# A change to a kernel

A Trainium2 kernel in raw Bass. Each change is traced through the code before it is run; then its result is given, and at the end why.

## The inputs

The reference program's inputs, by name, type and shape:

~~~text
x: float32 [4, 512, 512]
ctx_1024: float32 [4, 512, 256]
g_xattn: float32 [2]
g_ffn: float32 [2]
L0_xattn_in_proj_w: float32 [512, 256]
L0_xattn_conv_w: float32 [512, 4]
L0_xattn_conv_b: float32 [512]
L0_xattn_x_proj_w: float32 [48, 512]
L0_xattn_dt_proj_w: float32 [512, 16]
L0_xattn_dt_proj_b: float32 [512]
L0_xattn_A_log: float32 [512, 16]
L0_xattn_D: float32 [512]
L0_ffn_gate_weight: float32 [16, 512]
L0_ffn_expert_bias: float32 [16]
L0_ffn_gate_proj: float32 [16, 256, 512]
L0_ffn_up_proj: float32 [16, 256, 512]
L0_ffn_down_proj: float32 [16, 512, 256]
L0_ffn_shared_gate: float32 [256, 512]
L0_ffn_shared_up: float32 [256, 512]
L0_ffn_shared_down: float32 [512, 256]
L1_xattn_in_proj_w: float32 [512, 256]
L1_xattn_conv_w: float32 [512, 1, 4]
L1_xattn_conv_b: float32 [512]
L1_xattn_x_proj_w: float32 [48, 512]
L1_xattn_dt_proj_w: float32 [512, 16]
L1_xattn_dt_proj_b: float32 [512]
L1_xattn_A_log: float32 [512, 16]
L1_xattn_D: float32 [512]
L1_ffn_base_w: float32 [512, 512]
L1_ffn_base_b: float32 [512]
L1_ffn_router_w: float32 [8, 512]
L1_ffn_router_b: float32 [8]
L1_ffn_lora_A: float32 [8, 512, 16]
L1_ffn_lora_B: float32 [8, 16, 512]
~~~

## The kernel

This version passes the check below. Parts that the changes do not touch are left out, as marked.

~~~python
from contextlib import ExitStack
import concourse.bass as bass
from concourse import mybir
F32 = mybir.dt.float32
I32 = mybir.dt.int32
U32 = mybir.dt.uint32
ALU = mybir.AluOpType
ACT = mybir.ActivationFunctionType
AX = mybir.AxisListType
P = 128
NB, L, D = 4, 512, 512
DM, NS, DR, DC = 256, 16, 16, 4
ET, QT, KC = D // P, L // P, DM // P
NT = NB * QT
NE, TOPK, NGRP, GKEEP, SCALING = 16, 4, 4, 2, 2.5
GSZ = NE // NGRP
INNER = 256
IT = INNER // P
TILE = 256
RT = TILE // P
# ... lines 21 to 23 left out
WGU = ET * INNER
# ... lines 25 to 28 left out
CHC = DC + 3 + NS
C_CB, C_DB, C_D, C_A = DC, DC + 1, DC + 2, DC + 3
# ... lines 31 to 35 left out
FIRST_B = NB + 1
# ... lines 37 to 39 left out
BLOCKS = [1 if k else RT for k in KINDS]
# ... lines 41 to 43 left out
PPR = 8
# ... lines 45 to 48 left out
def build(nc, t):
    with ExitStack() as ctx:
        def sb(name, shape, dt=F32):
            return ctx.enter_context(nc.sbuf_tensor(name, shape, dt))
        def sem(name):
            return ctx.enter_context(nc.semaphore(name))
        X = sb("x_res", [P, NT, D])
        Y = sb("y_scan", [P, NB, ET, L])
        DEL = sb("delta", [P, 2, ET, L])
        DU = sb("du", [P, 2, ET, L])
        DA = sb("decay", [P, 2, 2, L])
        W = sb("state", [P, 4, 2, L])
        BC = sb("bc_rows", [P, 4, 2, L])
        SW = sb("softplus_tmp", [P, ET, L])
        ZS = sb("z_gate", [P, QT, D])
        YSB = sb("expert_out", [P, RT, D])
        HB = sb("hidden", [P, 2, 2 * TILE])
        MW = sb("expert_w", [P, 2, WPK])
        CTX = sb("ctx_t", [P, KC, L])
        INW = sb("in_w", [P, KC, D])
        XPW = sb("xproj_w", [P, 2, ET, DR + 2 * NS])
        DTW = sb("dt_w", [DR + 2 * NS, D])
        CH = sb("chan", [P, 2, ET, CHC])
        AN = sb("neg_a", [P, 2, ET, NS])
        XDBL = sb("x_dbl", [DR + 2 * NS, L])
        ID = sb("ident", [P, P])
# ... lines 75 to 77 left out
        GW = sb("router_w", [P, ET, NE])
# ... lines 79 to 81 left out
        MV = sb("mean_var", [P, QT, 2])
        RS = sb("rstd", [P, QT])
        NBI = sb("neg_mean_rstd", [P, QT])
        SC = sb("scores", [P, QT, NE])
        RK = sb("rank", [P, NT, NE])
        CW = sb("route_w", [P, NT, NE])
        SEL = sb("selected", [P, NT, NE])
        SM = sb("small", [P, 8, QT * NE])
# ... lines 90 to 93 left out
        def flat(ap):
            return ap.rearrange("p a b -> p (a b)")
        ST = SM[:, 7, 0:QT * 6].rearrange("p (q s) -> p q s", s=6)
        XN, XNT = Y[:, 2], Y[:, 3]
        T1, T2 = flat(ZS[:, 0:2]), flat(ZS[:, 2:4])
        IDX = SEL[:, :, :].rearrange("p t e -> p (t e)")[:, 0:NCH].bitcast(I32)
        FREE = MW[:, 1, 4 * L:]
# ... lines 101 to 106 stand in the diff
        XST = flat(ZS[:, RT:QT]).rearrange("p (k r) -> p k r", k=ET)
        HT = HB[:, :, :].rearrange("p s (i r) -> p s i r", i=IT)
        GK = [W[:, 0:2].rearrange("p a b n -> p (a b) n"), W[:, 2:4].rearrange("p a b n -> p (a b) n"),
              DA[:, :, :, :].rearrange("p a b n -> p (a b) n"),
              MW[:, 1, 0:QT * D].rearrange("p (q n) -> p q n", q=QT)]
        BW = MW[:, 0, 0:ET * D].rearrange("p (k n) -> p k n", k=ET)
        LA = MW[:, 0, ET * D:ET * D + ET * MR].rearrange("p (k n) -> p k n", k=ET)
        LB = MW[:, 1, QT * D:QT * D + D]
        BB = SW[:, 0, :]
        DAS = [DA[:, 0], DA[:, 1]] + [
            MW[:, 1, a * 2 * L:(a + 1) * 2 * L].rearrange("p (m n) -> p m n", m=2) for a in range(2)]
        XN1, XNT1 = [DEL[:, 0], DEL[:, 1]], [DU[:, 0], DU[:, 1]]
        MID, MIDT = BC[:, 0, 0:1].rearrange("p a (q n) -> p (a q) n", q=QT), BC[:, 1, 0]
        PS = ctx.enter_context(nc.psum_tensor("banks", [P, 8, 512], F32))
        PRE = [PS[:, 4], PS[:, 5]]
        AUX = [PS[:, 6], PS[:, 7]]
        INDEX = PRE[1][:, 0:NCH]
        MIDL = [bank[:, 0:2 * MR].rearrange("p (q m) -> p q m", m=MR) for bank in (PRE[0], AUX[0])]
        XT = PS[:, 0:2].rearrange("p a (k r) -> p a k r", k=ET // 2)
        bc_d = nc.dram_tensor("bc_d", (STAGES, 2 * NS, L), F32, kind="Internal").ap()
        xn_d = nc.dram_tensor("xn_d", (NB * L, D), F32, kind="Internal").ap()
        ys_d = nc.dram_tensor("ys_d", (NCH * P, D), F32, kind="Internal").ap()
# ... lines 129 to 132 left out
        ld_chan, ld_proj, ld_small, ld_shared = sem("ld_chan"), sem("ld_proj"), sem("ld_small"), sem("ld_shared")
        ld_x = [sem(f"ld_x{b}") for b in range(NB)]
        ld_inw, ld_dtw, ld_ffn1 = sem("ld_inw"), sem("ld_dtw"), sem("ld_ffn1")
        ctx_in, bc_stored = sem("ctx_in"), sem("bc_stored")
        bc_in = [sem(f"bc_in{u}") for u in range(BODY)]
        xn_stored = sem("xn_stored")
        xs_in = [sem(f"xs_in{i}") for i in range(2)]
        tw_in = [sem(f"tw_in{i}") for i in range(2)]
        ys_stored, out_stored = sem("ys_stored"), sem("out_stored")
# ... lines 142 to 147 stand in the diff
        delta_ready, seed_ready, du_ready = sem("delta_ready"), sem("seed_ready"), sem("du_ready")
        da_ready, mulb_done, scan_done = sem("da_ready"), sem("mulb_done"), sem("scan_done")
        mulc_done, w_free, y_half, y4_ready = sem("mulc_done"), sem("w_free"), sem("y_half"), sem("y4_ready")
        var_ready, std_step, std_ready, zn_ready, zs_ready = sem("var_ready"), sem("std_step"), sem("std_ready"), sem("zn_ready"), sem("zs_ready")
        yg_done, yt_done, xacc = sem("yg_done"), sem("yt_done"), sem("xacc")
        xn_ready, xnt_done, xnt_ready = sem("xn_ready"), sem("xnt_done"), sem("xnt_ready")
        router_done, sc_ready, ranked = sem("router_done"), sem("sc_ready"), sem("ranked")
        counted, counts_read, slots_ready = sem("counted"), sem("counts_read"), sem("slots_ready")
        split_ready, placed, rowhot, chunkhot = sem("split_ready"), sem("placed"), sem("rowhot"), sem("chunkhot")
        indexed, index_ready = sem("indexed"), sem("index_ready")
        shgu_done, shsil_ready, shh_ready, shdown_done, shacc = (
            sem("shgu_done"), sem("shsil_ready"), sem("shh_ready"), sem("shdown_done"), sem("shacc"))
        xt_done, xst_ready, gu_done, sil_ready, h_ready = (
            sem("xt_done"), sem("xst_ready"), sem("gu_done"), sem("sil_ready"), sem("h_ready"))
        hg_ready, y_done, yev, dve_step = sem("hg_ready"), sem("y_done"), sem("yev"), sem("dve_step")
        combined, exp_ready, shift_ready = sem("combined"), sem("exp_ready"), sem("shift_ready")
        mid_done, midg_ready, midt_done, midt_ready, ffn_done, x_final = (
            sem("mid_done"), sem("midg_ready"), sem("midt_done"), sem("midt_ready"), sem("ffn_done"), sem("x_final"))
        def pre_bank(s, et):
            return PS[:, et] if s == 0 else PRE[et % 2]
        def dt_bank(s, et):
            return (PRE[0], AUX[0])[et % 2] if s == FIRST_B else pre_bank(s, et)
        def rows_of(j):
            if j % 2 == 0:
                return ZS[:, 0:RT]
            return Y[:, 3, 0:RT] if j < SWAP else CTX[:, :, :]
        def chunk_of(j):
            halves = sum(KINDS[:j])
            return RT * FULL + halves if KINDS[j] else RT * (j - halves)
        def expert_at(j):
            return chunk_of(j) - RT * FULL + FULL if KINDS[j] else chunk_of(j) // RT
        def out_bank(j, r):
# ... lines 180 to 185 stand in the diff
            return s % 2 if s < NB else s - NB
        def da_slots(s, turn):
            return 4 if s < FIRST_B else 2
        def place(s, i, c):
            if s < FIRST_B:
                k = i * HPT + c
                return k % NS, k // NS, k % BODY
            return i * BODY + c // 2, c % 2, c // 2
        def row_loads(s, i, c):
            if s < FIRST_B:
                return HPT * s + (i * HPT + c) // BODY + 1
            return HPT * FIRST_B + TURNS * (s - FIRST_B) + i + 1
        def drive(s):
            return PS[:, 2:4] if s < FIRST_B else PS[:, 6:8]
        def bcast2(row):
            return row.unsqueeze(1).to_broadcast([P, 2, L])
        block = ctx.enter_context(nc.Block())
        @block.sync
        def _(sp):
            def load_ctx(s):
# ... lines 206 to 208 left out
                sp.dma_start(CTX[:, :, :], t["ctxT"].rearrange("(k p) n -> p k n", p=P)[:, :, b * L:(b + 1) * L]
                             ).then_inc(ctx_in, 16)
            def load_layer_in(layer):
                if layer:
                    sp.wait_ge(inproj_done, ET * NB)
                sp.dma_start(INW[:, :, :], t[f"in_wT{layer}"].rearrange("(k p) n -> p k n", p=P)).then_inc(ld_inw, 16)
            def load_layer_dt(layer):
                if layer:
                    sp.wait_ge(dt_done, ET * NB)
                sp.dma_start(DTW[2 * NS:, :], t[f"dtT{layer}"]).then_inc(ld_dtw, 16)
# ... lines 219 to 225 left out
            def load_pair(s, i, u):
                if s == FIRST_B and i == 0:
# ... lines 228 to 231 left out
            def load_tile_w(j, slot):
                if j >= 2:
                    sp.wait_ge(y_done, DONE[j - 1])
                at = expert_at(j)
                e = sp.value_load(TE[0:1, at:at + 1], min_val=0, max_val=NE - 1)
                sp.dma_start(MW[:, slot, :], t["moe_w"][bass.ds(e, 1), :, :].rearrange("a p n -> p (a n)")
                             ).then_inc(tw_in[slot], 16)
            def store_tile(j):
                sp.wait_ge(yev, DONE[j + 1])
                at, n = chunk_of(j), BLOCKS[j]
                sp.dma_start(ys_c[:, at:at + n, :], YSB[:, 0:n, :]).then_inc(ys_stored, 16)
# ... lines 243 to 245 left out
            for layer in range(2):
                sp.dma_start(CH[:, layer], t[f"chan{layer}"].rearrange("(e p) n -> p e n", p=P)).then_inc(ld_chan, 16)
                sp.dma_start(XPW[:, layer], t[f"xprojT{layer}"].rearrange("(e p) n -> p e n", p=P)).then_inc(ld_proj, 16)
# ... lines 249 to 269 left out
            sp.wait_ge(bc_stored, 16 * FIRST_B)
# ... lines 271 to 281 left out
            def tile_turn(s, i):
                for u in range(BODY):
# ... lines 284 to 292 left out
                    if m == 0:
                        sp.wait_ge(scan_done, HS * FIRST_B + PRE_SCAN)
# ... lines 295 to 299 left out
            sp.wait_ge(bc_stored, 16 * (FIRST_B + 1))
# ... lines 301 to 323 left out
        def _(pool):
            pool.sem_inc(mulc_done, PRE_MULC)
            nc.gpsimd.memset(ID[:, :], 0.0).then_inc(masks, 1)
            nc.gpsimd.memset(ON[:, :], 1.0).then_inc(masks, 1)
            nc.gpsimd.memset(TRI[:, :, :], 1.0).then_inc(masks, 1)
            pool.wait_ge(masks, 3)
            nc.gpsimd.affine_select(out=ID[:, :], in_=ID[:, :], compare_op=ALU.not_equal, fill=1.0, base=0,
                                    pattern=[[-1, P]], channel_multiplier=1).then_inc(masks, 1)
            nc.gpsimd.affine_select(out=US[:, :], in_=ON[:, :], compare_op=ALU.is_gt, fill=0.0, base=0,
                                    pattern=[[1, P]], channel_multiplier=-1).then_inc(masks, 1)
            nc.gpsimd.affine_select(out=TRI[:, :, :], in_=TRI[:, :, :], compare_op=ALU.is_gt, fill=0.0, base=0,
                                    pattern=[[1, NE], [-1, NE]], channel_multiplier=0).then_inc(masks, 1)
# ... lines 336 to 345 left out
            def step_corr(s, h):
                pool.wait_ge(w1_ready, 4 * s if s <= FIRST_B else 4 * s - 2 + 2 * h)
                sw = two(SW, h)
                nc.gpsimd.tensor_tensor(sw, two(DEL[:, s % 2], h), sw, ALU.subtract).then_inc(corr_ready, 1)
# ... lines 350 to 369 left out
            def gather_rows(j):
# ... lines 371 to 374 left out
                for r in range(BLOCKS[j]):
                    at = chunk_of(j) + r
                    nc.gpsimd.indirect_dma_start(
                        out=rows_of(j)[:, r, :], out_offset=None, in_=xn_d,
                        in_offset=bass.IndirectOffsetOnAxis(ap=IDX[:, at:at + 1], axis=0)).then_inc(xs_in[j % 2], 16)
# ... lines 380 to 389 left out
            for s in range(FIRST_B, STAGES):
                for i in range(TURNS):
                    for c in range(HPT):
                        mul_c(s, i, c)
                        m = TPS * (s - FIRST_B) + i * BODY + c // 2
# ... lines 395 to 404 left out
            def add_bias(b):
# ... lines 406 to 408 left out
                nc.gpsimd.tensor_tensor(xr, xr, BB.unsqueeze(1).to_broadcast([P, QT, D]), ALU.add).then_inc(bias_added, 1)
# ... lines 410 to 423 left out
        def _(act):
            def conv_tap(s, pair):
                for et in (2 * pair, 2 * pair + 1):
                    conv_tap_one(s, et)
            def conv_tap_one(s, et):
# ... lines 429 to 441 stand in the diff
                if s:
                    act.wait_ge(bc_stored, 16 * s)
                    act.wait_ge(dt_done, ET * s)
                nc.scalar.activation(XDBL[:, :], PRE[0][0:DR + 2 * NS, :], ACT.Copy).then_inc(xdbl_ready, 1)
                act.wait_ge(xdbl_ready, s + 1)
                act.dma_start(bc_d[s], XDBL[0:2 * NS, :]).then_inc(bc_stored, 16)
            def step_abs(s, pair):
                for et in (2 * pair, 2 * pair + 1):
                    step_abs_one(s, et)
            def step_abs_one(s, et):
# ... lines 452 to 458 left out
                bias = CH[:, lay(s), et, C_DB:C_DB + 1]
                nc.scalar.activation(DEL[:, s % 2, et, :], dt_bank(s, et), ACT.Abs, bias=bias)
                nc.scalar.activation(Y[:, yslot(s), et, :], dt_bank(s, et), ACT.Relu, bias=bias).then_inc(dt_read, 1)
            def step_exp(s):
                act.wait_ge(dt_read, ET * (s + 1))
                dl, sw = flat(DEL[:, s % 2]), flat(SW[:, :, :])
                nc.scalar.activation(dl, dl, ACT.Exp, scale=-1.0).then_inc(e_ready, 2)
                if s:
                    act.wait_ge(e_ready, 2 * (s + 1))
                    act.wait_ge(delta_ready, 2 * s)
                    nc.scalar.activation(sw, dl, ACT.Identity, bias=1.0).then_inc(w1_ready, 2)
                    act.wait_ge(w1_ready, 4 * s - 2)
                    nc.scalar.activation(sw, sw, ACT.Identity, bias=NEG1[:, :]).then_inc(w1_ready, 2)
            def step_log(s):
                act.wait_ge(corr_ready, 2 * (s + 1))
                nc.scalar.activation(flat(DEL[:, s % 2]), flat(DEL[:, s % 2]), ACT.Ln, bias=1.0).then_inc(ln_ready, 2)
            def two(t, h):
                return flat(t[:, 2 * h:2 * h + 2])
            def exp_half(s, h):
                act.wait_ge(dt_read, ET * s + 2 * (h + 1))
                nc.scalar.activation(two(DEL[:, s % 2], h), two(DEL[:, s % 2], h), ACT.Exp, scale=-1.0).then_inc(e_ready, 1)
            def plus_half(s, h):
                act.wait_ge(e_ready, 2 * s + h + 1)
                act.wait_ge(delta_ready, 2 * s)
                nc.scalar.activation(two(SW, h), two(DEL[:, s % 2], h), ACT.Identity, bias=1.0).then_inc(w1_ready, 1)
            def minus_half(s, h):
                act.wait_ge(w1_ready, 4 * s - 3 + 2 * h)
                nc.scalar.activation(two(SW, h), two(SW, h), ACT.Identity, bias=NEG1[:, :]).then_inc(w1_ready, 1)
            def log_half(s, h):
                act.wait_ge(corr_ready, 2 * s + h + 1)
                nc.scalar.activation(two(DEL[:, s % 2], h), two(DEL[:, s % 2], h), ACT.Ln, bias=1.0).then_inc(ln_ready, 1)
# ... lines 490 to 492 left out
            def seed_half(s, h):
                act.wait_ge(relu_added, 2 * (s + 1))
                act.wait_ge(u_ready, ET * (s + 1))
                for et in (2 * h, 2 * h + 1):
                    ins = nc.scalar.activation(Y[:, yslot(s), et, :], DU[:, s % 2, et, :], ACT.Identity,
                                               scale=CH[:, lay(s), et, C_D:C_D + 1])
                ins.then_inc(seed_ready, 1)
            def z_gate(f):
                act.wait_ge(zn_ready, 2 * f + 1)
                b = f % NB
                for q in range(QT):
                    ins = nc.scalar.activation(ZS[:, q, :], X[:, b * QT + q, :], ACT.Silu, bias=NBI[:, q:q + 1],
                                               scale=RS[:, q:q + 1])
                ins.then_inc(zs_ready, 1)
            def norm(f, xn):
# ... lines 508 to 510 left out
                for q in range(QT):
                    nc.scalar.activation(xn[:, q, :], X[:, (f % NB) * QT + q, :], ACT.Identity, bias=NBI[:, q:q + 1],
                                         scale=RS[:, q:q + 1]).then_inc(xn_ready, 1)
# ... lines 514 to 519 left out
            def rstd_exp(v):
                act.wait_ge(std_step, v + 1)
                nc.scalar.activation(RS[:, :], RS[:, :], ACT.Exp, scale=-0.5).then_inc(std_ready, 1)
            def decay(s, i, c):
# ... lines 524 to 526 left out
                for m in range(2):
                    et = 2 * half + m
                    ins = nc.scalar.activation(DAS[c % n][:, m, 1:], DEL[:, s % 2, et, 1:], ACT.Exp,
                                               scale=AN[:, lay(s), et, state:state + 1])
                ins.then_inc(da_ready, 1)
            def keep_half(s):
                act.wait_ge(w_free, HS * s + NS + PRE_W)
                nc.scalar.activation(flat(Y[:, yslot(s), 0:2]), flat(PS[:, 0:2]), ACT.Copy).then_inc(y_half, 1)
            def mark_rows(n):
# ... lines 536 to 540 left out
                for c in range(PPR):
                    at = c % TOPK * NT + PPR // TOPK * n + c // TOPK
                    ins = nc.scalar.activation(hot[:, c, :], COUNT1, ACT.Abs, bias=NROW1[:, at:at + 1])
                ins.then_inc(placed, 1)
                act.wait_ge(placed, n + 1)
                for a in range(PPR // TOPK):
                    g = PPR // TOPK * n + a
                    own = flat(hot[:, TOPK * a:TOPK * a + TOPK, :])
                    ins = nc.scalar.activation(own, own, ACT.Relu, bias=ROWID[:, g:g + 1], scale=NROWID[:, g:g + 1])
                ins.then_inc(rowhot, 1)
            def norm_t(f, xnt, ks):
                for k in ks:
# ... lines 553 to 555 left out
                    nc.scalar.activation(xnt[:, k, :], AUX[k % 2], ACT.Copy).then_inc(xnt_ready, 1)
            def route_exp(f):
                act.wait_ge(router_done, f + 1)
                nc.scalar.activation(SC[:, :, :], AUX[0][:, 0:QT * NE].rearrange("p (q e) -> p q e", e=NE), ACT.Exp,
                                     scale=-1.0).then_inc(sc_ready, 1)
            def shared_tanh(b, it):
# ... lines 562 to 564 left out
                nc.scalar.activation(HB[:, it, :], AUX[0], ACT.Tanh, scale=0.5).then_inc(shsil_ready, 1)
            def tile_rows(j, h):
# ... lines 567 to 570 left out
                nc.scalar.activation(XST[:, 2 * h:2 * h + 2, 0:n], XT[:, h, :, 0:n], ACT.Copy).then_inc(xst_ready, 1)
            def tile_tanh(j, it):
# ... lines 573 to 576 left out
                nc.scalar.activation(HT[:, j % 2, it, 0:n], PS[:, it, 0:n], ACT.Tanh, scale=0.5).then_inc(sil_ready, 1)
            def tile_out(j):
                if j:
                    act.wait_ge(ys_stored, j * 16)
                for r in range(BLOCKS[j]):
                    act.wait_ge(y_done, DONE[j] + r + 1)
                    nc.scalar.activation(YSB[:, r, :], out_bank(j, r), ACT.Copy).then_inc(yev, 1)
# ... lines 584 to 586 left out
            nc.scalar.activation(TG[:, 2:3], TG[:, 2:3], ACT.Copy, scale=0.5).then_inc(tg_ready, 1)
            act.wait_ge(ld_chan, 32)
            for layer in range(2):
                nc.scalar.activation(AN[:, layer], CH[:, layer, :, C_A:C_A + NS], ACT.Exp).then_inc(a_ready, 1)
            act.wait_ge(a_ready, 2)
            nc.scalar.activation(AN[:, :, :, :], AN[:, :, :, :], ACT.Copy, scale=-1.0).then_inc(a_ready, 1)
            act.wait_ge(a_ready, 3)
# ... lines 594 to 599 stand in the diff
                step_abs(0, pair)
            step_exp(0)
            step_log(0)
            seed(0)
            for s in range(FIRST_B):
                f, p, g = s - 1, s + 1, s - 2
                act.wait_ge(delta_ready, 2 * (s + 1))
                for c in range(HPT):
                    decay(s, 0, c)
                    if c == 1:
                        conv_tap(p, 0)
                        if g >= 0:
# ... lines 612 to 622 stand in the diff
                        if i == 1 and c == 3:
                            x_dbl(p)
                        if i == 2 and c == 1:
                            step_abs(p, 0)
                        if i == 2 and c == 3:
                            keep_half(s)
# ... lines 629 to 634 stand in the diff
                    decay(s, TURNS - 1, c)
                    if c == 1 and f >= 0:
                        norm(f, XN)
                    if c == 3 and f >= 0:
                        norm_t(f, XNT, (0, 1))
                    if c == 4:
# ... lines 641 to 653 left out
            for c in range(HPT):
                decay(s, 1, c)
                if c == 1:
                    norm(f, XN)
                if c == 3:
                    norm_t(f, XNT, (0, 1))
                if c == 4:
# ... lines 661 to 667 stand in the diff
            keep_half(s)
            shared_tanh(f, 1)
            for c in range(HPT):
                mark_rows(c)
                decay(s, 2 + (c + 4) // HPT, (c + 4) % HPT)
                if c == 5:
# ... lines 674 to 681 left out
            act.wait_ge(w_free, HS * FIRST_B + PRE_W)
            nc.scalar.activation(flat(Y[:, 0, 2:4]), flat(PS[:, 0:2]), ACT.Copy).then_inc(y4_ready, 1)
            def tile_turn(s, i, prep):
                p = s + 1
                for u in range(BODY):
                    n = i * BODY + u
                    j = TPS * (s - FIRST_B) + n - 1
# ... lines 689 to 733 left out
            for s in range(FIRST_B, STAGES):
# ... lines 735 to 738 left out
            nc.scalar.activation(BB, BB, ACT.Copy, scale=TG[:, 3:4]).then_inc(bias_ready, 1)
            for b in range(NB + 1):
# ... lines 741 to 748 left out
                if l >= 0:
# ... lines 750 to 752 left out
                    nc.scalar.activation(MIDT, PRE[1], ACT.Copy).then_inc(midt_ready, 1)
# ... lines 754 to 757 left out
        @block.tensor
        def _(pe):
            def in_proj(s, pair):
                pe.wait_ge(ctx_in, 16 * (s + 1))
                pe.wait_ge(ld_inw, 16 * (lay(s) + 1))
                if s:
# ... lines 764 to 770 stand in the diff
                    mm.then_inc(inproj_done, 1)
            def in_one(s, et):
# ... lines 773 to 784 stand in the diff
                for et in ets:
                    pe.wait_ge(u_ready, ET * s + et + 1)
                    mm = nc.tensor.matmul(PRE[0][0:DR + 2 * NS, :], XPW[:, lay(s), et, :], DU[:, s % 2, et, :],
                                          start=(et == 0), stop=(et == ET - 1))
                if et == ET - 1:
                    mm.then_inc(xproj_done, 1)
            def dt_proj(s, pair):
                for et in (2 * pair, 2 * pair + 1):
                    dt_one(s, et)
            def dt_one(s, et):
                pe.wait_ge(xdbl_ready, s + 1)
                pe.wait_ge(ld_dtw, 16 * (lay(s) + 1))
                if s == FIRST_B and et == 1:
# ... lines 798 to 802 left out
            def sum_skip(s, half):
# ... lines 804 to 807 left out
                for m in range(2):
                    nc.tensor.matmul(PS[:, m], ID[:, :], Y[:, yslot(s), 2 * half + m, :], start=True, stop=True)
            def sum_state(s, i, c):
# ... lines 811 to 813 left out
                for m in range(2):
                    mm = nc.tensor.matmul(PS[:, m], ID[:, :], W[:, c % 4, m, :],
                                          start=False, stop=True, skip_group_check=True)
                mm.then_inc(w_free, 1)
            def y_transposes(f, y, lts):
                pe.wait_ge(yg_done, f + 1)
                for lt in lts:
                    if lt >= 2:
                        pe.wait_ge(xacc, QT * f + lt - 1)
                    for et in range(ET):
                        mm = nc.tensor.transpose(AUX[lt % 2][:, et * P:(et + 1) * P], y[:, et, lt * P:(lt + 1) * P], ID[:, :])
                    mm.then_inc(yt_done, 1)
            def norm_transposes(f, xn, ks):
                pe.wait_ge(xn_ready, QT * (f + 1))
                for k in ks:
                    if k >= 2:
                        pe.wait_ge(xnt_ready, ET * f + k - 1)
                    for q in range(QT):
                        mm = nc.tensor.transpose(AUX[k % 2][:, q * P:(q + 1) * P], xn[:, q, k * P:(k + 1) * P], ID[:, :])
                    mm.then_inc(xnt_done, 1)
            def route(f):
                pe.wait_ge(xnt_ready, ET * (f + 1))
                for q in range(QT):
                    for k in range(ET):
                        mm = nc.tensor.matmul(AUX[0][:, q * NE:(q + 1) * NE], XNT[:, k, q * P:(q + 1) * P], GW[:, k, :],
                                              start=(k == 0), stop=(k == ET - 1))
                mm.then_inc(router_done, 1)
            def shared_in(b, it):
# ... lines 842 to 846 left out
                for g in range(2):
                    for k in range(ET):
                        at = g * WGU + k * INNER + it * P
                        mm = nc.tensor.matmul(AUX[g], MW[:, 0, at:at + P], XNT[:, k, :], start=(k == 0), stop=(k == ET - 1))
                mm.then_inc(shgu_done, 1)
            def shared_out(b, qs):
                pe.wait_ge(shh_ready, IT * (b + 1))
                for q in qs:
                    for it in range(IT):
                        at = 2 * WGU + it * D
                        mm = nc.tensor.matmul(AUX[q % 2], HB[:, it, q * P:(q + 1) * P], MW[:, 0, at:at + D],
                                              start=(it == 0), stop=(it == IT - 1))
                    mm.then_inc(shdown_done, 1)
            def tile_transposes(j, h):
# ... lines 861 to 863 left out
                for k in range(2):
                    for r in range(BLOCKS[j]):
                        at = (2 * h + k) * P
                        mm = nc.tensor.transpose(XT[:, h, k, r * P:(r + 1) * P], rows_of(j)[:, r, at:at + P], ID[:, :])
                mm.then_inc(xt_done, 1)
            def index_round(n):
                pe.wait_ge(rowhot, n + 1)
                pe.wait_ge(chunkhot, n + 1)
                for c in range(PPR):
                    mm = nc.tensor.matmul(INDEX, ROWHOT[n % 3][:, c, :], CHUNKHOT[n % 3][:, c // TOPK, c % TOPK, :],
                                          start=(n == 0 and c == 0), stop=(n == ROUNDS - 1 and c == PPR - 1))
                mm.then_inc(indexed, 1)
            def tile_in(j):
# ... lines 877 to 879 left out
                for it in range(IT):
                    pe.wait_ge(h_ready, j * 2 + (it - 1 + PRE_H))
                    for g in range(2):
                        for k in range(ET):
                            at = g * WGU + k * INNER + it * P
                            mm = nc.tensor.matmul(PS[:, it, g * TILE:g * TILE + n], MW[:, u % 2, at:at + P],
                                                  XST[:, k, 0:n], start=(k == 0), stop=(k == ET - 1))
                    mm.then_inc(gu_done, 1)
            def tile_out(j, it):
                u = j
                pe.wait_ge(h_ready, j * 2 + (it + 1 + PRE_H))
                for r in range(BLOCKS[j]):
                    if it == 0 and DONE[j] + r >= 2:
                        pe.wait_ge(yev, DONE[j] + r - 1)
                    at = 2 * WGU + it * D
                    mm = nc.tensor.matmul(out_bank(j, r), HT[:, u % 2, it, r * P:(r + 1) * P], MW[:, u % 2, at:at + D],
                                          start=(it == 0), stop=(it == IT - 1))
                    if it == IT - 1:
                        mm.then_inc(y_done, 1)
            pe.sem_inc(w_free, PRE_W)
            pe.wait_ge(masks, 6)
            for pair in range(2):
                in_proj(0, pair)
            x_proj(0)
            for pair in range(2):
                dt_proj(0, pair)
            in_proj(1, 0)
            for s in range(FIRST_B):
                f, p, g = s - 1, s + 1, s - 2
# ... lines 909 to 926 stand in the diff
                if s == NB:
                    break
                x_proj(p)
                for i in range(1, TURNS - 1):
                    for c in range(HPT):
# ... lines 932 to 934 left out
                for c in range(HPT):
# ... lines 936 to 946 left out
                    if c == 4:
                        in_proj(p + 1, 0)
# ... lines 949 to 984 left out
            pe.wait_ge(scan_done, HS * FIRST_B + PRE_SCAN)
            for h in range(2):
                tile_transposes(0, h)
            def tile_turn(s, i, prep):
                p = s + 1
                for u in range(BODY):
                    n = i * BODY + u
                    j = TPS * (s - FIRST_B) + n - 1
# ... lines 993 to 995 left out
                    for it in range(IT):
                        if j < NTILE - 1:
                            tile_transposes(j + 1, it)
                        tile_out(j, it)
                    if prep:
# ... lines 1001 to 1007 stand in the diff
                        if n in (7, 8):
                            dt_proj(p, n - 7)
            for s in range(FIRST_B, STAGES):
                for i in range(TURNS):
                    tile_turn(s, i, s + 1 < STAGES)
# ... lines 1013 to 1020 left out
            for b in range(NB + 1):
                f, l = NB + b, b - 1
                if l >= 0:
# ... lines 1024 to 1029 left out
                    for q in range(QT):
                        mm = nc.tensor.transpose(PRE[1][:, q * P:(q + 1) * P], MID[:, q, :], ID[:, :])
                    mm.then_inc(midt_done, 1)
# ... lines 1033 to 1035 left out
                if l >= 0:
                    base(l, 3)
                    pe.wait_ge(midt_ready, l + 1)
                    for q in range(QT):
                        nc.tensor.matmul(PS[:, q], MIDT[:, q * P:(q + 1) * P], LB, start=False, stop=True,
                                         skip_group_check=True).then_inc(ffn_done, 1)
                if b < NB:
# ... lines 1043 to 1045 left out
                    for q in range(QT):
                        for k in range(ET):
                            mm = nc.tensor.matmul(MIDL[q // 2][:, q % 2, :], xnt[:, k, q * P:(q + 1) * P], LA[:, k, :],
                                                  start=(k == 0), stop=(k == ET - 1))
                    mm.then_inc(mid_done, 1)
        @block.vector
        def _(dve):
            steps = [0]
            def link(ins):
                steps[0] += 1
                ins.then_inc(dve_step, 1)
                dve.wait_ge(dve_step, steps[0])
            def conv(s, pair, taps=range(DC - 1)):
                sl = s % 2
                for m in taps:
                    j = DC - 2 - m
                    for h in range(2):
                        et, sh = 2 * pair + h, DC - 1 - j
                        if m == 0:
                            dve.wait_ge(tap_first, ET * s + et + 1)
                        else:
                            dve.wait_ge(conv_step, 3 * ET * s + 6 * pair + 2 * (m - 1) + h + 1)
                        nc.vector.scalar_tensor_tensor(
                            out=DU[:, sl, et, sh:], in0=pre_bank(s, et)[:, 0:L - sh], scalar=CH[:, lay(s), et, j:j + 1],
                            in1=DU[:, sl, et, sh:], op0=ALU.mult, op1=ALU.add).then_inc(conv_step, 1)
            def conv_one(s, et):
                for m in range(DC - 1):
                    j = DC - 2 - m
                    sh = DC - 1 - j
# ... lines 1075 to 1081 stand in the diff
            def step_round(s):
                dl, sw = flat(DEL[:, s % 2]), flat(SW[:, :, :])
                if s:
                    dve.wait_ge(w1_ready, 4 * s)
                else:
                    dve.wait_ge(e_ready, 2)
                    link(nc.vector.tensor_scalar(sw, dl, 1.0, -1.0, ALU.add, ALU.add))
                nc.vector.tensor_tensor(sw, dl, sw, ALU.subtract).then_inc(corr_ready, 2)
            def step_relu(s):
                sw = flat(SW[:, :, :])
                dve.wait_ge(corr_ready, 2 * (s + 1))
                nc.vector.tensor_tensor(sw, sw, flat(Y[:, yslot(s)]), ALU.add).then_inc(relu_added, 2)
            def step_sum(s):
                dl = flat(DEL[:, s % 2])
                dve.wait_ge(relu_added, 2 * (s + 1))
                dve.wait_ge(ln_ready, 2 * (s + 1))
                nc.vector.tensor_tensor(dl, dl, flat(SW[:, :, :]), ALU.add).then_inc(delta_ready, 2)
            def delta_u(s, h):
# ... lines 1100 to 1102 left out
                du = flat(DU[:, s % 2, 2 * h:2 * h + 2])
                nc.vector.tensor_tensor(du, du, flat(DEL[:, s % 2, 2 * h:2 * h + 2]), ALU.mult).then_inc(du_ready, 1)
            def stats(b):
                for q in range(QT):
                    ins = nc.vector.bn_stats(ST[:, q, :], X[:, b * QT + q, :])
                link(ins)
                for q in range(QT):
                    ins = nc.vector.bn_aggr(MV[:, q, :], ST[:, q, :])
                link(ins)
                nc.vector.tensor_scalar(RS[:, :], MV[:, :, 1], EPS, None, ALU.add).then_inc(var_ready, 1)
            def scan_gate(f, y, src):
                dve.wait_ge(zs_ready, f + 1)
                nc.vector.tensor_tensor(flat(y), src, flat(ZS[:, :, :]), ALU.mult).then_inc(yg_done, 1)
            def gate_halves(f):
# ... lines 1117 to 1119 left out
                nc.vector.tensor_tensor(flat(y[:, 2:4]), flat(PS[:, 0:2]), flat(ZS[:, 2:4]), ALU.mult)
                nc.vector.tensor_tensor(flat(y[:, 0:2]), flat(y[:, 0:2]), flat(ZS[:, 0:2]), ALU.mult).then_inc(yg_done, 1)
# ... lines 1122 to 1181 left out
            def slots():
# ... lines 1183 to 1211 left out
                link(nc.vector.tensor_scalar(upto, upto, float(FULL), None, ALU.min))
# ... lines 1213 to 1218 left out
                link(nc.vector.tensor_scalar(later, later, float(P), float(TILE * FULL), ALU.mult, ALU.add))
                first, inside, shift = small(9), small(10), small(11)
                link(nc.vector.tensor_scalar(first, before_e, float(TILE), None, ALU.mult))
                link(nc.vector.tensor_scalar(inside, pairs_in, float(TILE), None, ALU.mult))
# ... lines 1223 to 1234 left out
                slk = SM[:, 1:1 + TOPK, 0:NT]
                parts = [T1[:, k * n2:(k + 1) * n2].rearrange("p (t e) -> p t e", e=NE) for k in range(TOPK)]
                def of_rank(out, v):
                    for k in range(TOPK):
                        ins = nc.vector.scalar_tensor_tensor(out=parts[k], in0=RK[:, :, :], scalar=float(k), in1=v,
                                                             op0=ALU.is_equal, op1=ALU.mult)
                    link(ins)
                    for k in range(TOPK):
                        ins = nc.vector.reduce_sum(out[:, k, :], parts[k], AX.X)
                    link(ins)
# ... lines 1245 to 1256 stand in the diff
                link(nc.vector.tensor_tensor(ends[:, FULL:, :], upto2.unsqueeze(1).to_broadcast([P, HALF, NE]),
                                             count[:, 0:HALF].unsqueeze(2).to_broadcast([P, HALF, NE]), ALU.is_lt))
                num = SM[:, 7, 0:NTILE]
                link(nc.vector.reduce_sum(num, ends, AX.X))
                nc.vector.tensor_scalar(TE[:, :], num, float(NE - 1), None, ALU.min).then_inc(slots_ready, 1)
                dve.wait_ge(slots_ready, 2)
                of_rank(CWK, CW[:, :, :])
                dve.sem_inc(split_ready, 1)
            def mark_chunks(n):
# ... lines 1266 to 1268 left out
                own = CHUNK1.rearrange("p (k t) -> p t k", k=TOPK)[:, g:g + PPR // TOPK, :]
# ... lines 1270 to 1273 left out
            def mul_b(s, i, c):
# ... lines 1275 to 1278 left out
                nc.vector.tensor_tensor(drive(s), DU[:, s % 2, 2 * h:2 * h + 2, :], bcast2(BC[:, u, 0, :]),
                                        ALU.mult).then_inc(mulb_done, 1)
            def scan(s, i, c):
# ... lines 1282 to 1285 left out
                nc.vector.tensor_tensor_scan(flat(W[:, c % 4]), flat(DAS[c % da_slots(s, i)]), flat(drive(s)), 0.0, ALU.mult,
# ... lines 1287 to 1320 left out
            dve.wait_ge(masks, 6)
            link(nc.vector.tensor_tensor_scan(COUNT1, ON[:, :], ON[:, :], 0.0, ALU.mult, ALU.add))
            link(nc.vector.tensor_tensor(T1[:, 0:P], ID[:, :], COUNT1, ALU.mult))
            link(nc.vector.reduce_sum(SM[:, 0, 0:1], T1[:, 0:P], AX.X))
            link(nc.vector.tensor_scalar(SM[:, 0, 1:2], SM[:, 0, 0:1], -float(P + 1), None, ALU.add))
            link(nc.vector.tensor_scalar(ROWID, COUNT1[:, 0:NT], float(P), SM[:, 0, 1:2], ALU.mult, ALU.add))
            link(nc.vector.tensor_scalar(NROWID, ROWID, -1.0, None, ALU.mult))
            dve.wait_ge(ld_chan, 32)
            for pair in range(2):
                conv(0, pair)
# ... lines 1331 to 1335 left out
            for s in range(FIRST_B):
                f, p, g = s - 1, s + 1, s - 2
                for c in range(HPT):
                    unit(s, 0, c)
                    if c == 1:
                        delta_u(s, 1)
                    if c == 3:
                        if f >= 0:
                            dve.wait_ge(w_free, HS * s + PRE_W)
# ... lines 1345 to 1351 stand in the diff
                        scan_add(f, (0, 1), 0)
                    if c == 5 and f >= 0:
# ... lines 1354 to 1361 stand in the diff
                    break
                for i in range(1, TURNS - 1):
                    for c in range(HPT):
                        unit(s, i, c)
                if f >= 0:
                    norm_bias(2 * f + 1)
# ... lines 1368 to 1407 left out
            def tile_turn(s, i, prep):
                for u in range(BODY):
                    j = TPS * (s - FIRST_B) + i * BODY + u - 1
# ... lines 1411 to 1429 left out
            dve.wait_ge(w_free, HS * FIRST_B + PRE_W)
# ... lines 1431 to 1449 left out
            def lora_logits(b):
                dve.wait_ge(mid_done, b + 1)
                for h in range(2):
                    ins = nc.vector.tensor_tensor(v8(0)[:, 2 * h:2 * h + 2, :], MIDL[h][:, :, E1 * RANK1:],
# ... lines 1454 to 1458 left out
            def lora_gates(b):
# ... lines 1460 to 1474 left out
                for h in range(2):
                    gates = v8(3)[:, 2 * h:2 * h + 2, :].unsqueeze(3).to_broadcast([P, 2, E1, RANK1])
                    ins = nc.vector.tensor_tensor(by_expert(MID[:, 2 * h:2 * h + 2, :]),
                                                  by_expert(MIDL[h][:, :, 0:E1 * RANK1]), gates, ALU.mult)
                ins.then_inc(midg_ready, 1)
# ... lines 1480 to 1513 left out
    for layer in range(2):
# ... lines 1515 to 1549 left out
~~~

## The check

Each version is built for the chip and then run in the instruction-level simulator with its race detector on. The run must end, and the outputs must be finite and agree with the reference within bounds. A version can fail by a data race, a semaphore race, a deadlock, NaN or inf, wrong values, a read of memory that it has not written, or a refusal by the build. The simulator fills memory that was never written with NaN and refuses most reads of bytes that still belong to an earlier tile. The race detector takes semaphore waits and drains, with what follows from them, as order. Queue order serves between TensorE's matmuls and transposes, except in the row-tile case below; on another engine it does not order a compute instruction's write after an earlier compute instruction's read, whatever the distance. It also counts as data races, when nothing orders them, two engines on one PSUM bank and 32-partition quadrant, reads included; two matmuls from different row tiles of one tiling mode into one bank and quadrant; and two Pool instructions in which different Q7 cores both read or both write the same 16 partitions, the cores being counted from each operand's start partition. A wait on an engine's compute instruction covers its earlier compute instructions. Most reads of SBUF or PSUM bytes last written under another tensor's name are refused, padding included.

## Change 1, to the kernel above

~~~diff
--- before.py
+++ after.py
@@ -101,6 +101,8 @@
         COUNT1 = FREE[:, 0:P]
         ROWID, NROWID, NROW1 = FREE[:, P:P + NT], FREE[:, P + NT:P + 2 * NT], FREE[:, P + 2 * NT:P + 2 * NT + PAIRS]
         CHUNK1 = SM[:, 5, 0:PAIRS]
+        TAPS = [flat(YSB[:, :, :])[:, i * P:(i + 1) * P] for i in range(RT * D // P)]
+        TAPS += [FREE[:, 2 * P + i * P:3 * P + i * P] for i in range(ET * (DC - 1) - len(TAPS))]
         ROWHOT = [v.rearrange("p (c r) -> p c r", r=P) for v in (flat(XN[:, 0:2]), flat(XN[:, 2:4]), T1)]
         CHUNKHOT = [v.rearrange("p (t k j) -> p t k j", k=TOPK, j=NCH) for v in (
             flat(YSB[:, :, :])[:, 0:PPR * NCH], T2[:, 0:PPR * NCH], FREE[:, 2 * L - PPR * NCH:2 * L])]
@@ -142,6 +144,7 @@
         gathered = [sem(f"gathered{q}") for q in range(QT)]
         masks, zeroed, a_ready, tg_ready, counts = sem("masks"), sem("zeroed"), sem("a_ready"), sem("tg_ready"), sem("counts")
         inproj_done, tap_first, conv_step, u_ready = sem("inproj_done"), sem("tap_first"), sem("conv_step"), sem("u_ready")
+        taps_ready, conv_done = sem("taps_ready"), sem("conv_done")
         xproj_done, xdbl_ready, dt_done, dt_read = sem("xproj_done"), sem("xdbl_ready"), sem("dt_done"), sem("dt_read")
         e_ready, w1_ready, corr_ready, ln_ready = sem("e_ready"), sem("w1_ready"), sem("corr_ready"), sem("ln_ready")
         relu_added, bias_ready, bias_added = sem("relu_added"), sem("bias_ready"), sem("bias_added")
@@ -180,6 +183,8 @@
             return PS[:, 2 + (DONE[j] + r) % 2]
         def rows_in(j):
             return 16 * sum(BLOCKS[i] for i in range(j % 2, j + 1, 2))
+        def convs(s):
+            return 3 * ET * (s - FIRST_B) if s else 0
         def lay(s):
             return s // NB
         def yslot(s):
@@ -429,13 +434,27 @@
                 if s >= 2:
                     act.wait_ge(scan_done, HS * (s - 1) + PRE_SCAN)
                 act.wait_ge(inproj_done, ET * s + et + 1)
-                nc.scalar.activation(DU[:, s % 2, et, :], pre_bank(s, et), ACT.Identity, bias=CH[:, lay(s), et, C_CB:C_CB + 1],
-                                     scale=CH[:, lay(s), et, DC - 1:DC]).then_inc(tap_first, 1)
+                tap = nc.scalar.activation(DU[:, s % 2, et, :], pre_bank(s, et), ACT.Identity, bias=CH[:, lay(s), et, C_CB:C_CB + 1],
+                                           scale=CH[:, lay(s), et, DC - 1:DC])
+                if 1 <= s <= FIRST_B:
+                    tap = nc.scalar.activation(DEL[:, s % 2, et, :], pre_bank(s, et), ACT.Copy)
+                tap.then_inc(tap_first, 1)
+            def make_taps(layer):
+                if layer:
+                    act.wait_ge(conv_done, ET * (NB - 1))
+                for et in range(ET):
+                    for j in range(DC - 1):
+                        ins = nc.scalar.activation(TAPS[et * (DC - 1) + j], ID[:, :], ACT.Copy, scale=CH[:, layer, et, j:j + 1])
+                ins.then_inc(taps_ready, 1)
+            def silu_pair(s, pair):
+                for et in (2 * pair, 2 * pair + 1):
+                    act.wait_ge(conv_done, ET * (s - 1) + et + 1)
+                    nc.scalar.activation(DU[:, s % 2, et, :], pre_bank(s, et), ACT.Silu).then_inc(u_ready, 1)
             def conv_silu(s):
-                act.wait_ge(conv_step, 3 * ET * (s + 1))
+                act.wait_ge(conv_step, convs(s) + 3 * ET)
                 nc.scalar.activation(flat(DU[:, s % 2]), flat(DU[:, s % 2]), ACT.Silu).then_inc(u_ready, ET)
             def silu_one(s, et):
-                act.wait_ge(conv_step, 3 * ET * s + 3 * (et + 1))
+                act.wait_ge(conv_step, convs(s) + 3 * (et + 1))
                 nc.scalar.activation(DU[:, s % 2, et, :], DU[:, s % 2, et, :], ACT.Silu).then_inc(u_ready, 1)
             def x_dbl(s):
                 act.wait_ge(xproj_done, s + 1)
@@ -594,6 +613,8 @@
             act.wait_ge(zeroed, 5)
             for pair in range(2):
                 conv_tap(0, pair)
+            act.wait_ge(masks, 6)
+            make_taps(0)
             conv_silu(0)
             x_dbl(0)
             for pair in range(2):
@@ -612,11 +633,14 @@
                             shared_tanh(g, 1)
                     if c == 3 and f >= 0:
                         z_gate(f)
+                        silu_pair(p, 0)
+                    if c == 5 and f < 0:
+                        silu_pair(p, 0)
                     if c == 6:
                         conv_tap(p, 1)
                 if s == NB:
                     break
-                conv_silu(p)
+                silu_pair(p, 1)
                 for i in range(1, TURNS - 1):
                     for c in range(HPT):
                         decay(s, i, c)
@@ -629,6 +653,8 @@
                             step_abs(p, 1)
                         if i == 2 and c == 4:
                             step_exp(p)
+                        if s == NB - 2 and i == 2 and c == 6:
+                            make_taps(1)
                 if f >= 0:
                     rstd(2 * f + 1)
                 for c in range(HPT):
@@ -661,7 +687,7 @@
                     norm_t(f, XNT, (2, 3))
             route_exp(f)
             shared_tanh(f, 0)
-            conv_silu(p)
+            silu_pair(p, 1)
             x_dbl(p)
             for c in range(4):
                 decay(s, 2, c)
@@ -764,7 +790,7 @@
                     pe.wait_ge(dt_read, ET * s)
                 for et in (2 * pair, 2 * pair + 1):
                     if pair and s:
-                        pe.wait_ge(conv_step, 3 * ET * s + 4 + et - 1)
+                        pe.wait_ge(u_ready, ET * s + et - 1)
                     for k in range(KC):
                         mm = nc.tensor.matmul(pre_bank(s, et), INW[:, k, et * P:(et + 1) * P], CTX[:, k, :],
                                               start=(k == 0), stop=(k == KC - 1))
@@ -773,12 +799,24 @@
                 pe.wait_ge(ctx_in, 16 * (s + 1))
                 pe.wait_ge(dt_read, ET * s)
                 if et >= 2:
-                    pe.wait_ge(conv_step, 3 * ET * s + 3 * (et - 1))
+                    pe.wait_ge(conv_step, convs(s) + 3 * (et - 1))
                 for k in range(KC):
                     mm = nc.tensor.matmul(pre_bank(s, et), INW[:, k, et * P:(et + 1) * P], CTX[:, k, :],
                                           start=(k == 0), stop=(k == KC - 1))
                 mm.then_inc(inproj_done, 1)
+            def conv(s, et):
+                pe.wait_ge(taps_ready, lay(s) + 1)
+                pe.wait_ge(tap_first, ET * s + et + 1)
+                bank = pre_bank(s, et)
+                nc.tensor.matmul(bank, ID[:, :], DU[:, s % 2, et, :], start=True, stop=True)
+                for j in range(DC - 1):
+                    sh = DC - 1 - j
+                    mm = nc.tensor.matmul(bank[:, sh:], TAPS[et * (DC - 1) + j], DEL[:, s % 2, et, 0:L - sh],
+                                          start=False, stop=True, skip_group_check=True)
+                mm.then_inc(conv_done, 1)
             def x_proj(s):
+                if s:
+                    pe.wait_ge(u_ready, ET * s + 3)
                 x_some(s, range(ET))
             def x_some(s, ets):
                 pe.wait_ge(ld_proj, 32)
@@ -909,18 +947,25 @@
                 if g >= 0:
                     shared_out(g, (0, 1))
                 if f >= 0:
+                    conv(p, 0)
+                    conv(p, 1)
+                    in_proj(p, 1)
                     pe.wait_ge(yg_done, f + 1)
                 sum_skip(s, 0)
                 for c in range(HPT):
                     sum_state(s, 0, c)
+                    if f < 0 and c in (1, 2):
+                        conv(p, c - 1)
                     if c == 1 and f >= 0:
                         if g >= 0:
                             pe.wait_ge(shacc, QT * g + 2)
                         y_transposes(f, Y[:, yslot(f)], (0, 1))
                     if c == 2 and f >= 0:
                         y_transposes(f, Y[:, yslot(f)], (2, 3))
-                    if c == 3:
+                    if c == 3 and f < 0:
                         in_proj(p, 1)
+                    if c in (5, 6):
+                        conv(p, c - 3)
                     if c == 5 and g >= 0:
                         pe.wait_ge(xacc, QT * (f + 1))
                         shared_out(g, (2, 3))
@@ -1001,7 +1046,7 @@
                         if 1 <= n < 1 + ET:
                             in_one(p, n - 1)
                         if n == 5:
-                            pe.wait_ge(conv_step, 3 * ET * p + 3 * (ET - 1))
+                            pe.wait_ge(conv_step, convs(p) + 3 * (ET - 1))
                             x_some(p, (0, 1))
                         if n == 6:
                             x_some(p, (2, 3))
@@ -1075,7 +1120,7 @@
                     if m == 0:
                         dve.wait_ge(tap_first, ET * s + et + 1)
                     else:
-                        dve.wait_ge(conv_step, 3 * ET * s + 3 * et + m)
+                        dve.wait_ge(conv_step, convs(s) + 3 * et + m)
                     nc.vector.scalar_tensor_tensor(
                         out=DU[:, s % 2, et, sh:], in0=pre_bank(s, et)[:, 0:L - sh], scalar=CH[:, lay(s), et, j:j + 1],
                         in1=DU[:, s % 2, et, sh:], op0=ALU.mult, op1=ALU.add).then_inc(conv_step, 1)
@@ -1245,12 +1290,11 @@
                 of_rank(slk, slot)
                 nc.vector.tensor_copy(SLU[:, :, :], slk).then_inc(slots_ready, 1)
                 at = lambda v: v.rearrange("p (k t) -> p k t", k=TOPK)
-                link(nc.vector.tensor_scalar(at(NROW1), slk, 1.0 / P, -0.5 + 0.5 / P, ALU.mult, ALU.add))
+                link(nc.vector.tensor_scalar(at(NROW1), slk, 1.0 / P, 0.5 + 0.5 / P, ALU.mult, ALU.add))
                 link(nc.vector.tensor_scalar(CHUNK1, NROW1, float(1 << 23), -float(1 << 23), ALU.add, ALU.add))
                 link(nc.vector.scalar_tensor_tensor(out=at(NROW1), in0=at(CHUNK1), scalar=float(P), in1=slk, op0=ALU.mult,
                                                     op1=ALU.subtract))
-                nc.vector.tensor_scalar(CHUNK1, CHUNK1, 1.0, None, ALU.add)
-                link(nc.vector.tensor_scalar(NROW1, NROW1, -1.0, None, ALU.add))
+                link(nc.vector.tensor_scalar(NROW1, NROW1, -float(P + 1), None, ALU.add))
                 ends = T1[:, 0:(NTILE) * NE].rearrange("p (j e) -> p j e", e=NE)
                 nc.vector.tensor_tensor(ends[:, 0:FULL, :], upto.unsqueeze(1).to_broadcast([P, FULL, NE]),
                                         count[:, 0:FULL].unsqueeze(2).to_broadcast([P, FULL, NE]), ALU.is_lt)
@@ -1345,7 +1389,6 @@
                             gate_halves(f)
                         if 0 <= g:
                             shared_add(g, (0, 1))
-                        conv(p, 0)
                     if c == 2 and g >= 0:
                         shared_hidden(g, 1)
                     if c == 4 and f >= 0:
@@ -1354,8 +1397,6 @@
                         scan_add(f, (2, 3), 0)
                         dve.wait_ge(xacc, QT * (f + 1))
                         stats(f)
-                    if c == 6:
-                        conv(p, 1)
                 if g >= 0:
                     shared_add(g, (2, 3))
                 if s == NB:
~~~

### Trace

1. Hunks, in order.
- TAPS: 12 [P,128] views, 8 in YSB and 4 in FREE (`expert_w` slot 1).
- New semaphores `taps_ready`, `conv_done`.
- `convs(s)` rebases the `conv_step` counts.
- ACT: `conv_tap_one` also copies the bank to DEL for s = 1..5; `make_taps` and `silu_pair` are new; the waits of `conv_silu` and `silu_one` are rebased.
- ACT schedule: `make_taps(0)` and `make_taps(1)`; `silu_pair` replaces `conv_silu` for stages 1..5.
- PE: `in_proj` pair 1 waits `u_ready`; `in_one` is rebased; `conv` is new on PRE banks 4 and 5; `x_proj` gets a wait.
- PE schedule: conv calls are added, and `in_proj(p, 1)` moves earlier when f >= 0.
- PE and DVE tile turns: `conv_step` is rebased.
- `slots`: the arithmetic of CHUNK1 and NROW1 changes.
- DVE: `conv(p, 0)` and `conv(p, 1)` are removed.

2. Counts of `conv_step`. DVE still runs `conv(0, pair)`, which adds 12, with waits 3*ET*0 + ..., unchanged. Stages 1 to 5 add none. `convs(0)` = 0, `convs(6)` = 12, `convs(7)` = 24. At stage 6 `in_one` et=2 waits 12+3 = 15, which is the end of et=0. `x_some` waits 12+9 = 21, the end of et=2. `silu_one(6, 3)` waits 24. `conv_silu(0)` waits 12. All match the producers.

3. Convolution algebra. DU holds scale*x + bias with tap DC-1, and DEL holds x. `conv` writes ID·DU with start=True over all 512 columns, then for j = 0, 1, 2 adds diag(CH j)·DEL[0:L-sh] into `bank[:, sh:]` with sh = 3, 2, 1. This is the same shift that DVE applied. Per the Trainium skill's PSUM page, the first matmul clears the bank's bits and sets those of its columns, so the later ones accumulate. Operands are SBUF fp32, K = M = 128, and the output is at most one bank.

4. Does the new DEL copy overwrite live data? For p the slot is p%2, last used by stage f = p-2. `decay(f)` on ACT read it; an ACT write after an ACT read is not ordered by the queue. `act.wait_ge(scan_done, HS * (s - 1) + PRE_SCAN)` with s = p covers every scan through stage f; those scans consumed `da_ready`, which follows the decay reads. DVE's `delta_u(f)` precedes the last of those scans. Pool's `step_corr` reads are behind `corr_ready`, then `step_relu`. For p = 1, DEL slot 1 has not been used. After the conv, `step_abs_one` rewrites DEL from `dt_bank`; dt matmuls follow conv on PE through `xdbl_ready`. The ordering wait is among lines 452-458, left out, but a bank read needs it already.

5. PRE banks. Stage p: et 0 and 2 use bank 4, et 1 and 3 use bank 5. `tap_first` is incremented by the second activation, whose completion covers the first, so `conv` overwrites only after both reads. `silu_pair` waits `conv_done` ET*(s-1)+et+1; for s=1 that is 1..4, for s=5 it is 17..20, and conv adds four per stage. In-projection et=2 waits `u_ready` 4p+1 and et=3 waits 4p+2: the silus of et 0 and 1 have read those banks. `x_proj` writes bank 4, which silu et=2 reads; its new wait ET*s+3 closes that. The loop wait 4s+4 closes bank 5 before dt et=1. For stage 5 the `x_proj` call is left out. `index_round` writes bank 5 only after `rowhot`, whose `mark_rows` follows `silu_pair(p, 1)` on ACT, so that closes too.

6. Deadlock at s = 0? PE does sum_state 0, 1, conv(1,0), sum_state 2, conv(1,1), sum_state 3, `in_proj(1, 1)` waiting `u_ready` 5. ACT gives that at c=5, after decay 5, which needs only scan 1 out of its four slots. `conv_tap(1, 1)` at ACT c=6 then gets its in-projection. PE sum_state 5 needs scan 5 and decay 5, issued before `silu_pair`. conv(1,2) waits for ACT c=6, whose decay 6 needs scan 2. No cycle.

7. Deadlock at s = 1..4? PE now blocks before `yg_done` on `tap_first` and on `u_ready` 4p+1, 4p+2. ACT reaches `silu_pair(p, 0)` at c=3 after decays 0..3, `conv_tap(p, 0)` and `z_gate(f)`. The old path already needed `z_gate(f)` for `yg_done`, before sum_skip. `conv_tap(p, 0)` needs prior-stage scans, whose W slots earlier sum_states freed. For g >= 0, `shared_out(g, (0, 1))` still comes first; it needs `shared_tanh(g, 1)` at ACT c=1 and `shared_hidden` at DVE c=2, neither of which needs conv. Later, conv(p,2) at PE c=5 waits for ACT c=6, whose decay needs scan 2. `y_transposes` (2,3) waits for `scan_add` after DVE unit 4; that needs decay 4, after silu pair 0, whose convs precede on PE. `silu_pair(p, 1)` after the turn needs conv c=5, 6. All progress.

8. TAPS lifetime. 8*128 = 1024 fills YSB; FREE 256..768 lies past NROW1 (160 plus NT*TOPK = 64 ends at 224) and within 3072-2048 = 1024 columns. `make_taps(0)` runs after `ld_chan` and `masks` 6, so ID and CH are written. `make_taps(1)` at s=2 waits `conv_done` 12 = stages 1, 2, 3, the last of layer 0; conv(4) waits `taps_ready` 2. CHUNKHOT[0] is in YSB, and CHUNKHOT[2] may overlap the FREE taps. Their writes come after `slots`, which needs scores from `router_done` of f=3, issued on PE after conv(5,3). Whether the ranking code in lines 1122-1181 uses YSB as scratch is left out and cannot be decided.

9. Slots arithmetic. With slot = 128q + r, the new value is q + (r+0.5)/128 + 0.5, from q+0.504 to q+1.496, rounding to q+1. For q >= 1 the old path made q and then added 1. NROW1 = 128(q+1) - slot = 128 - r, minus 129 gives -(r+1), for q >= 1 the old value. Both are still behind `link`.

10. Removed DVE convs. DVE loses `tap_first` waits. DU for `mul_b` still comes through silu and `delta_u`; the latter's wait is in lines 1100-1102, left out. RS and NBI rewriting in `stats` is behind `zs_ready` in the gate step. No printed access loses its order. The context and `INW` loads count `inproj_done`, whose totals are unchanged.

11. Weighing. No fault is found. The riskiest new access is the DEL copy over an old stage's slot, closed by the `scan_done` wait; next is `x_proj` over bank 4, closed by `u_ready` ET*s+3. The remaining doubt is hidden use of YSB during stages 0 to 4. The forecast is a pass.

Verdict before the run: it passes the check (chance of passing: 80 in 100).

### Result

The version passed the check. It also gave the right result on a Trainium2 chip.

## Why change 1 passed

A near version failed with a data race:

~~~text
PsumBankConflict: PSUM bank conflict (core 0): PE WRITE(banks) and the earlier Activation READ(banks) both use PSUM bank 4, partitions 0-31, and nothing orders them: the earlier instruction is Activation instruction #65 and engine PE is only synchronized with Activation instructions through #64.
Prior Instruction I-2816 : ACT Activation wait:S[conv_done]>=3 out=[dt.float32@du_set+3072:[[4096, 128], [1, 512]]] in=[dt.float32@banks_set+2048:[[4096, 128], [1, 512]], 0, 1, 0] func=ActivationFunctionType.Silu  update:S[u_ready]++1
[cut]
~~~

From that version to this one:

~~~diff
--- before.py
+++ after.py
@@ -816,4 +816,6 @@
                 mm.then_inc(conv_done, 1)
             def x_proj(s):
+                if s:
+                    pe.wait_ge(u_ready, ET * s + 3)
                 x_some(s, range(ET))
             def x_some(s, ets):
~~~

Every new stage 1 to 5 has a new reader of the PRE banks: `silu_pair` reads `pre_bank(s, et)` on ACT, where the old silu read DU after DVE had finished with the banks. Convolutions 0 and 2 share bank 4, and `x_some` writes `PRE[0]`, also bank 4, with `start=(et == 0)`. For et=0 its own wait is only `u_ready` ET*s + 1, so silu et=2 may still be reading. The added `pe.wait_ge(u_ready, ET * s + 3)` makes PE wait for that silu.

The near version lacks the line. Its message names Activation #65, a Silu waiting `conv_done` >= 3 and reading `banks_set+2048`. For s=1 and et=2, the code gives 4*0 + 2 + 1 = 3, and 4 banks of 512 words give 2048, bank 4. Its increment brings `u_ready` to 7, which is ET*1 + 3. PE was synchronized only through #64. The PE write is not named; it is likely the first `x_some` matmul.

Before the change, `conv_silu` waited for all of the stage's `conv_step` increments, hence all DVE bank reads, before it raised `u_ready` by ET, which protected bank 4. The deciding rule comes from the check and the PSUM skill page: two engines on one bank and quadrant need an order, reads included.

The trace in hindsight. The forecast was right. Step 5 decided it: it saw that `x_proj` writes bank 4 while silu et=2 reads it, and closed that with ET*s+3, the very line that the near version lacks. Step 11 ranked it second, behind the DEL copy, although the near run makes it the shown risk. One detail is wrong, without effect on the forecast: step 10 has `stats` rewrite NBI, but the printed `stats` writes only ST, MV and RS. Steps 4, 5, 8 and 10 leaned in part on left-out lines: the wait before `step_abs_one` rewrites DEL, the stage-5 `x_proj` call, scratch use of YSB in the ranking code, and the wait in `delta_u`. The pass settles these for the check; the chip run gave the right result.

To carry over. When an elementwise read moves from an SBUF copy to the PSUM bank itself, list the next TensorE write to that bank and check that its wait counts the last reader of the bank, not just the operand that the matmul needs.
